# A change to a kernel

A Trainium2 kernel in raw Bass. Each change is traced through the code before it is run; then its result is given, and at the end why.

## The inputs

The reference program's inputs, by name, type and shape:

~~~text
L0_attn_x: float32 [4, 1024, 128]
L0_attn_in_proj_w: float32 [512, 128]
L0_attn_A_log: float32 [256, 16]
L0_attn_B_mat: float32 [256, 16]
L0_attn_C_mat: float32 [256, 16]
L0_attn_out_proj_w: float32 [128, 256]
L0_attn_ln_w: float32 [128]
L0_attn_ln_b: float32 [128]
L0_ffn_gate_w: float32 [128, 8]
L0_ffn_gate_b: float32 [8]
L0_ffn_w1: float32 [8, 128, 256]
L0_ffn_b1: float32 [8, 256]
L0_ffn_w2: float32 [8, 256, 128]
L0_ffn_b2: float32 [8, 128]
L1_attn_Wq: float32 [8, 128, 128]
L1_attn_Wk: float32 [8, 128, 128]
L1_attn_Wv: float32 [8, 128, 128]
L1_ffn_router_w: float32 [64, 128]
L1_ffn_correction_bias: float32 [64]
L1_ffn_up_w: float32 [64, 128, 64]
L1_ffn_down_w: float32 [64, 64, 128]
L1_ffn_shared_up_w: float32 [128, 256]
L1_ffn_shared_down_w: float32 [256, 128]
L2_attn_in_proj_w: float32 [512, 128]
L2_attn_conv_w: float32 [256, 1, 4]
L2_attn_conv_b: float32 [256]
L2_attn_x_proj_w: float32 [33, 256]
L2_attn_A_log: float32 [16]
L2_attn_D: float32 [256]
L2_attn_out_proj_w: float32 [128, 256]
L2_ffn_router_w: float32 [8, 128]
L2_ffn_W1: float32 [8, 128, 512]
L2_ffn_b1: float32 [8, 512]
L2_ffn_W2: float32 [8, 512, 128]
L2_ffn_b2: float32 [8, 128]
L3_attn_W_qkvb: float32 [3088, 128]
L3_attn_W_o: float32 [128, 1024]
L3_attn_ln_g: float32 [128]
L3_attn_ln_b: float32 [128]
L3_ffn_gate_w: float32 [128, 8]
L3_ffn_experts: float32 [8, 128, 128]
~~~

## The kernel

This version passes the check below. Parts that the changes do not touch are left out, as marked.

~~~python
import concourse.bass as bass
from concourse import mybir
from contextlib import ExitStack
F32 = mybir.dt.float32
BF16 = mybir.dt.bfloat16
U32 = mybir.dt.uint32
ALU = mybir.AluOpType
ACT = mybir.ActivationFunctionType
AX = mybir.AxisListType
P = 128
BATCH, SEQ, C = 4, 1024, 128
T = BATCH * SEQ
NT = T // P
# ... lines 14 to 19 left out
class Chain:
    def __init__(self, eng, sem, base=0):
        self.eng, self.sem, self.base, self.n = eng, sem, base, 0
    def link(self, ins):
        self.n += 1
        ins.then_inc(self.sem, 1)
        self.eng.wait_ge(self.sem, self.base + self.n)
def bcast(ap, n):
    return ap.unsqueeze(len(ap.shape)).to_broadcast(list(ap.shape) + [n])
class Stage:
    def __init__(self, nc, name):
        self.nc, self.name, self.ctx, self.sems = nc, name, ExitStack(), []
    def __enter__(self):
        return self
    def __exit__(self, *a):
        self.ctx.close()
        self.nc.clear_and_free_semaphores(self.sems)
        self.nc.all_engine_barrier()
    def sb(self, name, shape, dt=F32):
        return self.ctx.enter_context(self.nc.sbuf_tensor(f"{self.name}_{name}", shape, dt))
    def ps(self, name, shape=(P, 512), dt=F32):
        return self.ctx.enter_context(self.nc.psum_tensor(f"{self.name}_{name}", list(shape), dt))
    def sem(self, name):
        self.sems.append(self.nc.alloc_semaphore(f"{self.name}_{name}"))
        return self.sems[-1]
class Norm:
    def __init__(self, nc, s, X, XN, XT, ident, banks):
        self.nc, self.X, self.XN, self.XT, self.ident, self.banks = nc, X, XN, XT, ident, banks
# ... lines 48 to 100 left out
def mixer_and_top2(nc, X, XN, XT, ident, x_dram, in_proj_w, A_log, B_mat, C_mat, out_proj_w, ln_w, ln_b, gate_w, gate_b, w1, b1, w2, b2):
    DI, DS = B_mat.shape
# ... lines 103 to 107 left out
    HT = H // P
    NH = E * HT
# ... lines 110 to 114 left out
    LAST_TURN, NORM_IN, PROJECT, MIXED, GATES, STD, TURN_IN, LOGITS, EXP, REACH, SPREAD_W = 1, 2, 4, 9, 10, 13, 15, 18, 21, 20, 27
# ... lines 116 to 130 left out
    with Stage(nc, "mix") as s:
# ... lines 132 to 143 left out
        S, G = (s.sb(n, [P, NSEG, SEQ]) for n in ("S", "G"))
# ... lines 145 to 164 left out
        lg, ex, rank, tmp = (s.sb(n, [P, TPB, E]) for n in ("lg", "ex", "rank", "tmp"))
# ... lines 166 to 171 left out
        pj, po, ph = ([s.ps(f"{n}{k}") for k in range(2)] for n in ("pj", "po", "ph"))
        acc, tr = s.ps("acc"), s.ps("tr")
        w_in, c_in, w_mm, w_copied, exp_ready, pj_mm, pj_used, scanned, y_ready = (s.sem(n) for n in (
            "w_in", "c_in", "w_mm", "w_copied", "exp_ready", "pj_mm", "pj_used", "scanned", "y_ready"))
        reach_ready, most_ready, out_mm, x_added, ch, fix, apart = (s.sem(n) for n in (
# ... lines 177 to 187 left out
        with nc.Block() as block:
# ... lines 189 to 220 left out
            def _(pe):
# ... lines 222 to 318 left out
                for k in range(CT):
                    last = nc.tensor.transpose(pj[1][:, k * P:(k + 1) * P], wo[:, k * P:(k + 1) * P], ident[:])
# ... lines 321 to 488 left out
            def _(dve):
                c = Chain(dve, ch)
                tt, ts, stt, redu = nc.vector.tensor_tensor, nc.vector.tensor_scalar, nc.vector.scalar_tensor_tensor, nc.vector.tensor_reduce
                def correct(b, k, d):
# ... lines 493 to 496 left out
                    L = limS[:].rearrange("p k d -> p (k d)")[:, bass.ds(n, 1)]
# ... lines 498 to 511 left out
                def reaches(b):
                    dve.sem_inc(scanned, 1)
                    c.link(redu(mx[:], S[:], AX.X, ALU.max, apply_absolute_value=True))
                    for dr in range(2):
                        last = tt(reach[:, dr * CT:(dr + 1) * CT], absB[:], mx[:, dr * CT:(dr + 1) * CT].to_broadcast([P, CT, DS]), ALU.mult)
# ... lines 517 to 621 left out
                for d in range(DS):
                    last = nc.vector.memset(bit[:, :, d:d + 1], float(1 << d))
# ... lines 624 to 654 left out
def relu_attention(nc, X, XN, XT, ident, Wq, Wk, Wv):
# ... lines 656 to 662 left out
    with Stage(nc, "attn") as s:
# ... lines 664 to 686 left out
        with nc.Block() as block:
            @block.sync
            def _(sp):
                for dst, src in ((wq, Wq), (wk, Wk), (wv, Wv)):
                    sp.dma_start(dst[:], src.rearrange("h e d -> e h d")).then_inc(w_in, 16)
# ... lines 692 to 709 left out
            def _(pe):
                pe.wait_ge(w_in, 48)
                for h in range(H):
                    nc.tensor.matmul(sc[h // 4][:, (h % 4) * C:(h % 4 + 1) * C], wq[:, h], wk[:, h], start=True, stop=True)
                    last = nc.tensor.transpose(sc[2 + h // 4][:, (h % 4) * C:(h % 4 + 1) * C], wv[:, h], ident[:])
# ... lines 715 to 820 left out
def moe_grouped(nc, X, XN, XT, ident, router_w, bias, up_w, down_w, shared_up, shared_down):
    E, I = router_w.shape[0], up_w.shape[2]
    G, TOPG, K = 8, 4, 8
# ... lines 824 to 836 left out
    with Stage(nc, "grp") as s:
# ... lines 838 to 846 left out
        m1, m2, cnt, rank, tmp = (s.sb(n, [P, TPG, G]) for n in ("m1", "m2", "cnt", "rank", "tmp"))
# ... lines 848 to 855 left out
        ph, lx, po, tr = ([s.ps(f"{n}{k}") for k in range(2)] for n in ("ph", "lx", "po", "tr"))
# ... lines 857 to 859 left out
        up_mm, relu_done, sq_done, h_done, down_mm, o_copied, tr_mm, x_added, ch = (s.sem(n) for n in (
# ... lines 861 to 864 left out
        with nc.Block() as block:
# ... lines 866 to 889 left out
            def _(pool):
                nc.gpsimd.memset(reset[:], 1.0).then_inc(made, 1)
                pool.wait_ge(made, 1)
                nc.gpsimd.memset(reset[:, :, 0:1], 0.0).then_inc(made, 1)
# ... lines 894 to 998 left out
            def _(dve):
# ... lines 1000 to 1003 left out
                def flat(a):
                    return a[:].rearrange("p t g -> p (t g)")
# ... lines 1006 to 1093 left out
def selective_scan(nc, X, XN, XT, ident, in_proj_w, conv_w, conv_b, x_proj_w, A_log, D, out_proj_w):
    DI, TAPS = conv_w.shape[0], conv_w.shape[2]
    CT = DI // P
    N = A_log.shape[0]
    PAD = TAPS - 1
    L = 64
# ... lines 1100 to 1103 left out
    ROW = 1 + 2 * N
    with Stage(nc, "ssm") as s:
# ... lines 1106 to 1118 left out
        after = s.sb("after", [P, P])
# ... lines 1120 to 1150 left out
        G = s.sb("G", [P, 2, GROUP])
# ... lines 1152 to 1156 left out
        acc = s.ps("acc")
# ... lines 1158 to 1167 left out
        E_ready, EB_ready, bc_mm, G_ready, sum_mm, Mt_ready, y_mm, y_ready, out_mm, x_added, ch, ach = (s.sem(n) for n in (
# ... lines 1169 to 1173 left out
        with nc.Block() as block:
            @block.sync
            def _(sp):
                sp.dma_start(wi[:], in_proj_w.rearrange("(k p) c -> p k c", p=P)).then_inc(w_in, 16)
                sp.dma_start(wx[:], x_proj_w).then_inc(w_in, 16)
                sp.dma_start(wo[:], out_proj_w).then_inc(w_in, 16)
                sp.dma_start(cw[:], conv_w.rearrange("(k p) a t -> p k (a t)", p=P)).then_inc(c_in, 16)
                sp.dma_start(cbias[:], conv_b.rearrange("(k p) -> p k", p=P)).then_inc(c_in, 16)
                sp.dma_start(Ds[:], D.rearrange("(k p) -> p k", p=P)).then_inc(c_in, 16)
                sp.dma_start(negA[:], A_log.rearrange("(a n) -> a n", a=1).to_broadcast([P, N])).then_inc(c_in, 16)
                for k in range(P // N):
                    sp.dma_start(negArow[k * N:(k + 1) * N], A_log.rearrange("(n a) -> n a", a=1)).then_inc(c_in, 16)
            @block.gpsimd
            def _(pool):
# ... lines 1188 to 1211 left out
                for part in range(3):
                    pool.wait_ge(made, 19 + 4 * part)
                    for h in range(HALF):
                        base = -(h * 4 * N + part * N)
                        nc.gpsimd.affine_select(out=selC[:, :, h * L:(h + 1) * L], in_=selC[:, :, h * L:(h + 1) * L], compare_op=ALU.not_equal, fill=1.0,
                                                base=base, pattern=[[-1, N], [0, L]], channel_multiplier=1).then_inc(made, 1)
                        nc.gpsimd.affine_select(out=selR[:, h], in_=selR[:, h], compare_op=ALU.not_equal, fill=1.0,
                                                base=base, pattern=[[0, P // N], [-1, N]], channel_multiplier=1).then_inc(made, 1)
# ... lines 1220 to 1242 left out
            def _(pe):
# ... lines 1244 to 1246 left out
                for k in range(CT):
                    nc.tensor.transpose(pj[1][:, k * P:(k + 1) * P], wo[:, k * P:(k + 1) * P], ident[:])
                    last = nc.tensor.transpose(sm[:, k * P:k * P + ROW], wx[:, k * P:(k + 1) * P], ident[0:ROW, 0:ROW])
# ... lines 1250 to 1255 left out
                def project(b):
                    for n in range(8):
# ... lines 1258 to 1263 left out
                        at = b * SEQ + half * GROUP
# ... lines 1265 to 1468 left out
            def _(dve):
# ... lines 1470 to 1546 left out
                def mask(b):
# ... lines 1548 to 1550 left out
                    tt(Mt[:].rearrange("p i (h t) -> p i h t", h=HALF), acc[:].rearrange("p (i t) -> p i t", t=L).unsqueeze(2).to_broadcast([P, TPB, HALF, L]),
                       le[:].rearrange("p (h t) -> p h t", h=HALF).unsqueeze(1).to_broadcast([P, TPB, HALF, L]), ALU.mult).then_inc(Mt_ready, 1)
                def back(b):
                    par = b % 2
                    for k in range(CT):
                        for g in range(2):
                            m = b * 4 + k * 2 + g
                            at = slice(g * GROUP, (g + 1) * GROUP)
                            dve.wait_ge(y_mm, m + 1)
                            stt(yt[:, k, at], xc[:, par, k, at], Ds[:, k:k + 1], tp[g][:], ALU.mult, ALU.add).then_inc(yt_half, 1)
# ... lines 1561 to 1563 left out
                    for half in range(2):
                        t0 = b * TPB + half * TPG
                        tt(X[:, t0:t0 + TPG], pj[half][:].rearrange("p (t c) -> p t c", c=C), X[:, t0:t0 + TPG], ALU.add).then_inc(x_added, 1)
# ... lines 1567 to 1578 left out
def capacity_route(nc, X, XN, XT, ident, router_w, idx, rows, capacity, prefetch):
    E = router_w.shape[0]
    with Stage(nc, "route") as s:
        rw = s.sb("rw", [E, C])
        rwT = s.sb("rwT", [P, E])
        lg, ex, rank, tmp, hot = (s.sb(n, [P, NT, E]) for n in ("lg", "ex", "rank", "tmp", "hot"))
        hot16 = s.sb("hot16", [P, NT, E], BF16)
        red, prob, keep = (s.sb(n, [P, NT, 1]) for n in ("red", "prob", "keep"))
        pb = s.sb("pb", [P, T])
        before = s.sb("before", [P, P])
# ... lines 1589 to 1607 left out
        ahead_ready, cnt_mm, cnt_ready, cntT_mm, ch = (s.sem(n) for n in (
# ... lines 1609 to 1611 left out
        with nc.Block() as block:
            @block.sync
            def _(sp):
                sp.dma_start(rw[:], router_w).then_inc(rw_in, 16)
                prefetch(sp)
            @block.gpsimd
            def _(pool):
                nc.gpsimd.memset(steep[:], 100.0).then_inc(steep_made, 1)
                nc.gpsimd.memset(before[:], LEAST).then_inc(made, 1)
                nc.gpsimd.iota(number[:], pattern=[[P, NT]], base=(E - 1) * capacity, channel_multiplier=1).then_inc(made, 1)
                for e in range(E):
                    nc.gpsimd.memset(first[:, e:e + 1], float((e - 1) * capacity)).then_inc(made, 1)
                pool.wait_ge(made, 2 + E)
                nc.gpsimd.affine_select(out=before[:], in_=before[:], compare_op=ALU.is_gt, fill=0.0, base=0,
                                        pattern=[[1, P]], channel_multiplier=-1).then_inc(made, 1)
            @block.tensor
            def _(pe):
# ... lines 1629 to 1642 left out
                for i in range(NT):
# ... lines 1644 to 1646 left out
                    nc.tensor.transpose(bank[2 + g % 2][:, k * P:(k + 1) * P], prob[:, i].to_broadcast([P, P]), ident[:]).then_inc(pb_mm, 1)
# ... lines 1648 to 1663 left out
            def _(act):
# ... lines 1665 to 1674 left out
                for g in range(NG):
                    act.wait_ge(pb_mm, TPG * (g + 1))
                    nc.scalar.activation(pb[:, g * GROUP:(g + 1) * GROUP], bank[2 + g % 2][:], ACT.Copy).then_inc(pb_ready, 1)
                act.wait_ge(steep_made, 1)
                act.wait_ge(pb_ready, NG)
                for n, i in enumerate(ON_ACT):
# ... lines 1681 to 1684 left out
                    nc.scalar.activation(sign[:], pb[:], ACT.Sign, bias=prob[:, i], scale=-1.0).then_inc(sign_ready, 1)
# ... lines 1686 to 1696 left out
            def _(dve):
# ... lines 1698 to 1703 left out
                tt(lg[:], lg[:], red[:].to_broadcast([P, NT, E]), ALU.subtract).then_inc(shifted, 1)
                dve.wait_ge(exp_ready, 1)
                c.link(redu(red[:], ex[:], AX.X, ALU.add))
                nc.vector.reciprocal(prob[:], red[:]).then_inc(prob_ready, 1)
# ... lines 1708 to 1715 left out
                for i in range(NT):
                    a, b, p_i, to = i * P, (i + 1) * P, prob[:, i], ahead_of(i)
                    if i in ON_ACT:
                        wait_free(dve, i, ON_ACT)
                        stt(to[:, a:b], pb[:, a:b], p_i, before[:], ALU.subtract, ALU.is_lt).then_inc(diag_ready, 1)
# ... lines 1721 to 1726 left out
                    stt(to[:, a:b], pb[:, a:b], p_i, before[:], ALU.subtract, ALU.is_lt).then_inc(ahead_ready, 1)
# ... lines 1728 to 1741 left out
def moe_capacity(nc, X, XN, XT, ident, router_w, W1, b1, W2, b2):
    E, F = W1.shape[0], W1.shape[2]
    KT = F // P
    CAP = -(-T * 5 // (E * 4))
    TPE = CAP // P
    ROWS = (E - 1) * CAP
# ... lines 1748 to 1750 left out
    UNITS = [(0, g * TPG, TPG) for g in range(NG)]
# ... lines 1752 to 1754 left out
    with Stage(nc, "cap") as s:
# ... lines 1756 to 1764 left out
        def prefetch(sp):
            sp.dma_start(w1[:], W1.rearrange("e c f -> c e f")).then_inc(w_in, 16)
# ... lines 1767 to 1770 left out
            sp.dma_start(xs_dram[0:ROWS].rearrange("(a p) c -> p a c", p=P), zero[:]).then_inc(cleared, 16)
        with nc.Block() as block:
            @block.gpsimd
            def _(pool):
                nc.gpsimd.memset(zero[:], 0.0).then_inc(zeroed, 1)
                nc.gpsimd.iota(unused[:], pattern=[[P, (E - 1) * TPE]], base=T, channel_multiplier=1).then_inc(zeroed, 1)
                pool.wait_ge(zeroed, 2)
                nc.gpsimd.tensor_copy(zero[:, :, C], unused[:]).then_inc(zeroed, 1)
        capacity_route(nc, X, XN, XT, ident, router_w, idx, rows, CAP, prefetch)
        with Stage(nc, "experts") as s1:
# ... lines 1781 to 1794 left out
            def wait_stored(eng, U):
                if U < ND:
                    eng.wait_ge(stored[U % 4], 16 * (U // 4 + 1))
                else:
                    eng.wait_ge(put[U % 4], 16 * sum(n for V, (e, a, n) in enumerate(UNITS[:U + 1]) if V >= ND and V % 4 == U % 4))
            with nc.Block() as block:
                @block.gpsimd
                def _(pool):
                    pool.wait_ge(cleared, 16)
                    for i in range(NT):
                        nc.gpsimd.indirect_dma_start(xs_dram, bass.IndirectOffsetOnAxis(ap=idx[:, i:i + 1], axis=0), rows[:, i], None).then_inc(sent, 16)
                    pool.wait_ge(sent, 16 * NT)
                    for U in range(ND - 4, ND):
                        wait_stored(pool, U)
                    for U in range(ND, NU):
                        e, a, n = UNITS[U]
                        pool.wait_ge(place_ready, e)
                        pool.wait_ge(yo_ready, U + 1)
                        for t in range(n):
                            nc.gpsimd.indirect_dma_start(y_dram, bass.IndirectOffsetOnAxis(ap=place[:, e - 1, a + t:a + t + 1], axis=0),
                                                         yo[:, U % 4, t], None).then_inc(put[U % 4], 16)
                @block.sync
                def _(sp):
# ... lines 1818 to 1822 left out
                    def store(U):
                        e, a, n = UNITS[U]
                        r0 = a * P
                        sp.wait_ge(yo_ready, U + 1)
                        sp.dma_start(y_dram[r0:r0 + n * P].rearrange("(a p) c -> p a c", p=P), yo[:, U % 4, 0:n]).then_inc(stored[U % 4], 16)
# ... lines 1828 to 1837 left out
                    for g in range(NG):
                        r0 = g * GROUP
                        sp.dma_start(XN[:, g * TPG:(g + 1) * TPG], y_dram[r0:r0 + GROUP].rearrange("(a p) c -> p a c", p=P)).then_inc(back_in[g], 16)
# ... lines 1841 to 1892 left out
                def _(act):
                    act.wait_ge(w_in, 64)
                    for U, (e, a, n) in enumerate(UNITS):
                        for k in range(KT):
                            act.wait_ge(up_mm, U * KT + k + 1)
                            if k == 0 and U >= 2:
                                act.wait_ge(dn_mm, U - 1)
                            nc.scalar.activation(h[:, U % 2, k, 0:n * P], up[k % 2][:, 0:n * P], ACT.Relu,
                                                 bias=b1s[:, e * KT + k:e * KT + k + 1]).then_inc(relu_done, 1)
                        act.wait_ge(dn_mm, U + 1)
                        if U >= 2:
                            act.wait_ge(bk_mm, U - 1)
                        nc.scalar.activation(yT[:, U % 2, 0:n * P], dn[U % 2][:, 0:n * P], ACT.Identity, bias=b2s[:, e:e + 1]).then_inc(yT_ready, 1)
# ... lines 1906 to 1934 left out
def delta_rule(nc, X, XN, XT, ident, W_qkvb, W_o, ln_g, ln_b, gate_w, gates):
    S = BATCH
    D_ = 64
    NH = W_o.shape[1] // D_
    F = 2 * D_
    XP = D_ + 2
    JT = SEQ // P
    HQ = 4
    HD = NH * D_
    EPS = 1e-5
    SCALE = 1.0 / D_ ** 0.5
    UNIT_ROW = (0, 8, 13, 7)
    GROUPS, where = [], {}
    for s_ in range(S):
# ... lines 1949 to 1955 left out
    NORM = 16
    ROWS = NORM + 2 * S
    with Stage(nc, "delta") as s:
        wE = s.sb("wE", [P, 2, NH, XP])
        wv = s.sb("wv", [P, HD])
        wbT = s.sb("wbT", [P, NH])
        dots = s.sb("dots", [P, ROWS, JT, NH])
        h_dram = nc.dram_tensor("delta_h", [P, NT, C], F32).ap()
        h_out, h_in = s.sem("h_out"), s.sem("h_in")
        woT = s.sb("woT", [P, HD // P, C])
        with Stage(nc, "wload") as s1:
# ... lines 1967 to 1976 left out
            with nc.Block() as block:
                @block.sync
                def _(sp):
                    for part in range(3):
                        for h2 in range(2):
                            src = rows[:, part * D_:(part + 1) * D_, :].rearrange("(a g) o m -> g o a m", g=2)[h2]
                            sp.dma_start(wn[h2 * D_:(h2 + 1) * D_, part], src).then_inc(w_in, 16)
                    sp.dma_start(wbn[:], rows[:, 3 * D_, :]).then_inc(w_in, 16)
                    sp.dma_start(wo_n[:], W_o).then_inc(w_in, 16)
                    sp.dma_start(offset[:], ln_b.rearrange("(a c) -> a c", a=1).to_broadcast([P, C])).then_inc(offset_in, 16)
                    sp.wait_ge(norm.xn_ready, NT)
                    sp.dma_start(h_dram, XN[:]).then_inc(h_out, 16)
                @block.tensor
                def _(pe):
                    pe.wait_ge(w_in, 128)
                    for part in range(3):
                        for a in range(NCH):
                            last = nc.tensor.transpose(pw[part * 2 + a // 4][:, (a % 4) * P:(a % 4 + 1) * P], wn[:, part, a], ident[:])
                    nc.tensor.transpose(pw[6][:, 0:NH], wbn[:], ident[0:NH, 0:NH]).then_inc(w_mm, 1)
                    for a in range(NCH):
                        if a == 4:
                            pe.wait_ge(w_copied, 7)
                        last = nc.tensor.transpose(pw[7 if a < 4 else 0][:, (a % 4) * P:(a % 4 + 1) * P], wo_n[:, a * P:(a + 1) * P], ident[:])
                        if a % 4 == 3:
                            last.then_inc(w_mm, 1)
                    for g in range(NG):
                        norm.turn(pe, g)
                @block.scalar
                def _(act):
# ... lines 2006 to 2016 left out
                    nc.scalar.activation(wbT[:], pw[6][:, 0:NH], ACT.Copy).then_inc(w_copied, 1)
# ... lines 2018 to 2024 left out
                def _(dve):
                    norm.vector(dve)
                @block.gpsimd
                def _(pool):
                    pool.wait_ge(offset_in, 16)
                    for g in range(NG):
                        pool.wait_ge(norm.xn_ready, (g + 1) * TPG)
                        x = X[:, g * TPG:(g + 1) * TPG]
                        nc.gpsimd.tensor_tensor(x, x, offset[:].unsqueeze(1).to_broadcast([P, TPG, C]), ALU.add).then_inc(x_moved, 1)
                    pool.wait_ge(x_moved, NG)
        XTj = XT[:].rearrange("p (t j n) -> p t j n", t=S, j=JT)
        with Stage(nc, "dots") as s1:
# ... lines 2037 to 2043 left out
            UNITS = [(hq, rows) for hq in range(2) for rows in (FOLDED, SUMMED)]
            NU = len(UNITS)
            PB = 3
            ON_VECTOR = (3, 2)
# ... lines 2048 to 2059 left out
            def product(I, u, p):
                hq, rows = UNITS[u]
                s_, r0, i0, n = rows[p]
                hs = slice(hq * HQ, (hq + 1) * HQ)
                a0 = 2 * s_ + 1 + i0
                key = g[:, I % 2, 2 * s_:2 * s_ + 1, hs].to_broadcast([P, n, HQ, F])
# ... lines 2066 to 2075 left out
            with nc.Block() as block:
                @block.gpsimd
                def _(pool):
                    pool.wait_ge(h_out, 16)
                    for I in range(NI):
                        for u, p in PARTS:
                            s_, r0, i0, n = UNITS[u][1][p]
                            pool.wait_ge(g_ready, NF * I + 2 * s_ + 1 + i0 + n)
                            if p == 0:
                                wait_slot(pool, I, u)
                            dst, a, key = product(I, u, p)
                            nc.gpsimd.tensor_tensor(dst, a, key, ALU.mult).then_inc(pp_ready, 1)
# ... lines 2088 to 2122 left out
                def _(act):
# ... lines 2124 to 2131 left out
                    def clip(I, u, p):
                        wait_product(act, I, u, p)
                        s_, r0, i0, n = UNITS[u][1][p]
                        v_ = slot[(I * NU + u) % SLOTS][:, r0 + i0:r0 + i0 + n].rearrange("p n h f -> p (n h f)")
                        nc.scalar.activation(v_, v_, ACT.Relu).then_inc(relu_done, 1)
                    def sums(I, u, p):
# ... lines 2138 to 2142 left out
                        s_, r0, i0, n = rows[p]
                        for r in range(r0 + i0, r0 + i0 + n):
                            for h in range(HQ):
                                h0 = hh * HH + hq * HQ + h
                                v_ = slot[(I * NU + u) % SLOTS][:, r, h]
                                ins = nc.scalar.activation(v_, v_, ACT.Relu, accum_out=dots[:, 8 + r, j, h0:h0 + 1])
                        if p == 2:
                            ins.then_inc(summed, 1)
                    def keep_key(I):
                        hq, rows = UNITS[ON_VECTOR[0]]
                        s_ = rows[ON_VECTOR[1]][0]
                        act.wait_ge(g_ready, NF * I + 2 * s_ + 1)
                        if I:
                            act.wait_ge(vp_ready, I)
                        nc.scalar.activation(key_p[:].rearrange("p (h f) -> p h f", h=HQ), g[:, I % 2, 2 * s_, hq * HQ:(hq + 1) * HQ], ACT.Copy).then_inc(key_ready, 1)
# ... lines 2158 to 2184 left out
                def _(dve):
# ... lines 2186 to 2203 left out
                    def norms(I):
# ... lines 2205 to 2208 left out
                        redu(dots[:, NORM:NORM + NF, j, hh * HH:(hh + 1) * HH], g[:, I % 2], AX.X, ALU.add, apply_absolute_value=True).then_inc(n_ready, 1)
                    def collect(I, u):
# ... lines 2211 to 2216 left out
                        redu(dots[:, 0:8, j, h0:h0 + HQ], fold[:].rearrange("p (n h f) -> p n h f", h=HQ, f=FW),
# ... lines 2218 to 2221 left out
                    for I in range(NI):
# ... lines 2223 to 2229 left out
                        dst, a, key = product(I, *ON_VECTOR)
                        dve.wait_ge(key_ready, I + 1)
                        tt(dst, a, key_p[:].rearrange("p (a h f) -> p a h f", a=1, h=HQ).to_broadcast(list(a.shape)), ALU.mult).then_inc(vp_ready, 1)
                        norms(I + 1)
                    collect(NI - 1, 2)
# ... lines 2235 to 2330 stand in the diff
            lT = s1.sb("lT", [P, 2, HD // P, P])
            pv = [s1.ps(f"pv{k}") for k in range(2)]
            pt = [[s1.ps(f"pt{k}{h}") for h in range(2)] for k in range(2)]
            po, tr = s1.ps("po"), s1.ps("tr")
# ... lines 2335 to 2341 left out
            logits = po[:, GROUP - NT * E:].rearrange("p (i e) -> p i e", e=E)
            gw_in, logits_mm = s1.sem("gw_in"), s1.sem("logits_mm")
            affine_in, consts, diag_ready, ach, turned, xnT_ready, y_mm, y_taken, xt_ready, fch = (s1.sem(n) for n in (
                "affine_in", "consts", "diag_ready", "act_chain", "turned", "xnT_ready", "y_mm", "y_taken", "xt_ready", "factor_chain"))
            std_ready, factors_ready, normed = ([s1.sem(f"{n}{k}") for k in range(2)] for n in ("std_ready", "factors_ready", "normed"))
            NN = JT * S
            LAST = NN + 9
            STATS, NORM, TURN, GAIN, NORM_2, TURN_2, GATES = 4, 7, 8, 9, 11, 12, 13
            def due(n, at):
                j, k = divmod(n - at, S)
                return j if k == 0 and 0 <= j < JT else None
            v_mm, v_ready, acc_first, part_ready, added, acc_ready, t_mm, lT_ready, out_mm, x_done = (s1.sem(n) for n in (
                "v_mm", "v_ready", "acc_first", "part_ready", "added", "acc_ready", "t_mm", "lT_ready", "out_mm", "x_done"))
            NPART = S * (S - 1) // 2
            with nc.Block() as block:
                @block.tensor
                def _(pe):
# ... lines 2359 to 2366 left out
                    def sums(j, t):
# ... lines 2368 to 2371 left out
                        for a in range(HD // P):
                            ins = nc.tensor.transpose(pt[t % 2][a // 4][:, (a % 4) * P:(a % 4 + 1) * P],
                                                      acc[:, n % 2].rearrange("p h d -> p (h d)")[:, a * P:(a + 1) * P], ident[:])
                        ins.then_inc(t_mm, 1)
                    def gate(n):
                        j = due(n, GATES)
# ... lines 2378 to 2382 left out
                    def project(n):
# ... lines 2384 to 2394 left out
                        for a in range(HD // P):
                            nc.tensor.matmul(po[:, 0:C], lT[:, n % 2, a], woT[:, a], start=(a == 0), stop=False)
                        nc.tensor.matmul(po[:, 0:C], ident[:], XN[:, t * JT + j], start=False, stop=True).then_inc(out_mm, 1)
# ... lines 2398 to 2401 left out
                    def late(n):
                        j = due(n, TURN_2)
# ... lines 2404 to 2407 left out
                        j = due(n, TURN)
# ... lines 2409 to 2412 left out
                        j = due(n, GAIN)
                        if j is not None:
                            pe.wait_ge(xnT_ready, j + 1)
                            for t in range(S):
                                y = tr[:, t * P:(t + 1) * P]
# ... lines 2418 to 2423 stand in the diff
                    pe.wait_ge(diag_ready, 1)
                    pe.wait_ge(gw_in, 16)
                    for j in range(JT):
                        for t in range(S):
# ... lines 2428 to 2435 left out
                def _(act):
# ... lines 2437 to 2444 left out
                    def finish(n):
# ... lines 2446 to 2449 left out
                        nc.scalar.activation(XN[:, t * JT + j], po[:, 0:C], ACT.Copy, accum_out=total[:, 0, t:t + 1]).then_inc(x_done, 1)
                    def statistics(j, second, src):
                        c.link(nc.scalar.activation(negm[:, second], total[:, second], ACT.Copy, scale=-1.0 / C))
                        for t in range(S):
                            ins = nc.scalar.activation(square[:, t], src[:, t * JT + j], ACT.Square, bias=negm[:, second, t:t + 1],
                                                       accum_out=spread[:, second, t:t + 1])
                        c.link(ins)
                        nc.scalar.activation(dev[:, second], spread[:, second], ACT.Sqrt, bias=eps[:], scale=1.0 / C).then_inc(std_ready[second], 1)
                    def normalise(j, second, src):
                        act.wait_ge(factors_ready[second], j + 1)
                        for t in range(S):
                            ins = nc.scalar.activation(XN[:, t * JT + j], src[:, t * JT + j], ACT.Identity,
                                                       bias=move[:, second, t:t + 1], scale=rstd[:, second, t:t + 1])
                        ins.then_inc(normed[second], 1)
                    def late(n):
                        j = due(n, NORM_2)
                        if j is not None:
                            normalise(j, 1, X)
                        j = due(n, TURN_2)
                        if j is not None:
                            act.wait_ge(turned, 2 * j + 2)
                            nc.scalar.activation(XTj[:, :, j], tr[:].rearrange("p (t n) -> p t n", t=S), ACT.Copy).then_inc(xt_ready, 1)
                        j = due(n, STATS)
                        if j is not None:
                            act.wait_ge(x_done, S * (j + 1))
                            statistics(j, 0, XN)
                        j = due(n, NORM)
                        if j is not None:
                            normalise(j, 0, XN)
                        j = due(n, TURN)
                        if j is not None:
                            act.wait_ge(turned, 2 * j + 1)
                            nc.scalar.activation(xnT[:], tr[:], ACT.Copy).then_inc(xnT_ready, 1)
                        j = due(n, GAIN)
                        if j is not None:
                            act.wait_ge(y_mm, j + 1)
                            for t in range(S):
                                ins = nc.scalar.activation(X[:, t * JT + j], tr[:, t * P:(t + 1) * P], ACT.Copy, accum_out=total[:, 1, t:t + 1])
                            ins.then_inc(y_taken, 1)
# ... lines 2489 to 2494 stand in the diff
                    for j in range(JT):
                        for t in range(S):
                            n = j * S + t
                            act.wait_ge(t_mm, n + 1)
# ... lines 2499 to 2505 left out
                            late(n)
                    for n in range(NN, LAST + S):
                        finish(n - 1)
                        late(n)
# ... lines 2510 to 2515 stand in the diff
                def _(pool):
                    nc.gpsimd.memset(eps[:], LN_EPS).then_inc(consts, 1)
                @block.vector
                def _(dve):
                    tt = nc.vector.tensor_tensor
                    def factors(n):
                        for second, at in enumerate((NORM, NORM_2)):
                            j = due(n, at)
                            if j is not None:
# ... lines 2525 to 2530 stand in the diff
                    for j in range(JT):
                        for t in range(S):
                            n = j * S + t
# ... lines 2534 to 2536 left out
                            ins = tt(acc[:, n % 2], v[:, j % 2, 0], bcast(alpha[:, t, 0, j], D_), ALU.mult)
# ... lines 2538 to 2540 left out
                            for r in range(1, t + 1):
                                tt(part[:, r - 1], v[:, j % 2, r], bcast(alpha[:, t, r, j], D_), ALU.mult).then_inc(part_ready, 1)
                            for r in range(1, t + 1):
# ... lines 2544 to 2549 left out
                                ins = tt(acc[:, n % 2], acc[:, n % 2], part[:, r - 1], ALU.add)
# ... lines 2551 to 2556 left out
def sinkhorn_places(nc, ident, v, chosen, place, order_b, number, experts, w, w_in):
# ... lines 2558 to 2561 left out
    ROWS = BATCH * E
    EIGHT = 8
    with Stage(nc, "sink") as s:
# ... lines 2565 to 2570 left out
        left = s.sb("left", [ROWS, 2, SEQ])
        best = s.sb("best", [ROWS, TAKEN])
        spot = s.sb("spot", [ROWS, TAKEN], U32)
        spot_f = s.sb("spot_f", [ROWS, TAKEN])
        vt = [s.ps(f"vt{h}") for h in range(2)]
        sums_, ct = s.ps("sums"), s.ps("chosenT")
        made, own_ready, sums_mm, vt_mm, left_ready, spot_ready, chosen_mm = (s.sem(n) for n in (
            "made", "own_ready", "sums_mm", "vt_mm", "left_ready", "spot_ready", "chosen_mm"))
        best_ready, vp_ready, chosen_ready, ch = (s.sem(n) for n in ("best_ready", "vp_ready", "chosen_ready", "vector_chain"))
        with nc.Block() as block:
            @block.sync
            def _(sp):
                sp.dma_start(w[:], experts.rearrange("e c f -> c e f")).then_inc(w_in, 16)
            @block.gpsimd
            def _(pool):
                nc.gpsimd.memset(ones[:], 1.0).then_inc(made, 1)
                for e in range(E):
                    nc.gpsimd.memset(number[:, e:e + 1], e + 1.0).then_inc(made, 1)
            @block.tensor
            def _(pe):
                pe.wait_ge(made, 1)
                for it in range(ITERS):
                    pe.wait_ge(own_ready, it + 1)
                    nc.tensor.matmul(sums_[:, 0:ROWS], ones[:], own_sum[:].rearrange("p b e -> p (b e)"), start=True, stop=True).then_inc(sums_mm, 1)
                pe.wait_ge(vp_ready, 1)
                for t in range(TPB):
                    ins = nc.tensor.transpose(vt[t // TPG][0:ROWS, (t % TPG) * P:(t % TPG + 1) * P], vp[:, t].rearrange("p b e -> p (b e)"), ident[:])
                    if t % TPG == TPG - 1:
                        ins.then_inc(vt_mm, 1)
                pe.wait_ge(spot_ready, 1)
                nc.tensor.transpose(ct[:, 0:ROWS], spot_f[:], ident[0:ROWS, 0:ROWS]).then_inc(chosen_mm, 1)
            @block.scalar
            def _(act):
                for h in range(2):
                    act.wait_ge(vt_mm, h + 1)
                    nc.scalar.activation(left[:, 0, h * GROUP:(h + 1) * GROUP], vt[h][0:ROWS, :], ACT.Copy).then_inc(left_ready, 1)
            @block.vector
            def _(dve):
                c = Chain(dve, ch)
                tt, ts, redu = nc.vector.tensor_tensor, nc.vector.tensor_scalar, nc.vector.tensor_reduce
                v4 = v[:].rearrange("p (b t) e -> p b t e", b=BATCH)
                for it in range(ITERS):
                    redu(own_sum[:], v[:].rearrange("p (b t) e -> p b e t", b=BATCH), AX.X, ALU.add).then_inc(own_ready, 1)
                    dve.wait_ge(sums_mm, it + 1)
                    c.link(nc.vector.reciprocal(col[:], sums_[:, 0:ROWS].rearrange("p (b e) -> p b e", e=E)))
                    c.link(tt(v4, v4, col[:].unsqueeze(2).to_broadcast([P, BATCH, TPB, E]), ALU.mult))
                    c.link(redu(row[:], v[:], AX.X, ALU.add))
                    c.link(nc.vector.reciprocal(row[:], row[:]))
# ... lines 2619 to 2621 left out
                c.link(nc.vector.tensor_tensor_scan(place[:], ones[:, 0:1].to_broadcast([P, SEQ]), ones[:, 0:1].to_broadcast([P, SEQ]),
# ... lines 2623 to 2638 left out
                nc.vector.tensor_copy(chosen[:], ct[:, 0:ROWS]).then_inc(chosen_ready, 1)
                dve.wait_ge(chosen_ready, 1)
def sinkhorn_experts(nc, X, XN, XT, ident, out_dram, v, experts):
    E = experts.shape[0]
    EPB = GROUP // C
    SETS = 3
    TPB = SEQ // P
    ROWS = BATCH * E
# ... lines 2647 to 2649 left out
    with Stage(nc, "exp") as s:
        w = s.sb("w", [P, E, C])
        w_in = s.sem("w_in")
        chosen = s.sb("chosen", [P, ROWS])
# ... lines 2654 to 2660 left out
        key, taken = (s.sb(n, [P, NT, E]) for n in ("key", "taken"))
        rowm = s.sb("rowm", [P, NT, 1])
        rk = s.ps("rank")
        po = [[s.ps(f"po{k}{h}") for h in range(E // EPB)] for k in range(SETS)]
        out_mm, vec_added, part_ready, pool_added, ch, fold, x_out, hit_ready, rank_mm, coef_ready = (s.sem(n) for n in (
            "out_mm", "vec_added", "part_ready", "pool_added", "vector_chain", "fold", "x_out", "hit_ready", "rank_mm", "coef_ready"))
        with nc.Block() as block:
            @block.sync
            def _(sp):
                for g in range(NG):
                    sp.wait_ge(vec_added, (g + 1) * TPG // 2)
                    sp.wait_ge(pool_added, (g + 1) * TPG // 2)
                    sp.dma_start(out_dram[:, g * TPG:(g + 1) * TPG], X[:, g * TPG:(g + 1) * TPG]).then_inc(x_out, 16)
                sp.wait_ge(x_out, 16 * NG)
# ... lines 2675 to 2707 left out
            def _(act):
                for k in range(NT // 2):
                    i = 2 * k + 1
                    act.wait_ge(coef_ready, i // TPB + 1)
                    act.wait_ge(out_mm, i + 1)
                    if k >= 2:
                        act.wait_ge(pool_added, k - 1)
                    for e in range(E):
                        ins = nc.scalar.activation(part[:, k % 2, e * C:(e + 1) * C], po[i % SETS][e // EPB][:, (e % EPB) * C:(e % EPB + 1) * C],
                                                   ACT.Identity, scale=coef[:, i, e:e + 1])
                    ins.then_inc(part_ready, 1)
            @block.gpsimd
            def _(pool):
                c = Chain(pool, fold)
                for k in range(NT // 2):
                    i = 2 * k + 1
                    pool.wait_ge(part_ready, k + 1)
                    w_ = E * C // 2
                    while w_ >= C:
                        c.link(nc.gpsimd.tensor_tensor(part[:, k % 2, 0:w_], part[:, k % 2, 0:w_], part[:, k % 2, w_:2 * w_], ALU.add))
                        w_ //= 2
                    nc.gpsimd.tensor_tensor(X[:, i], X[:, i], part[:, k % 2, 0:C], ALU.add).then_inc(pool_added, 1)
            @block.vector
            def _(dve):
# ... lines 2732 to 2738 left out
                def coefficients(b):
# ... lines 2740 to 2748 left out
                    tt(coef[:, own], key[:, own], v[:, own], ALU.mult).then_inc(coef_ready, 1)
# ... lines 2750 to 2772 left out
        XN = s.sb("xn", [P, NT, C])
        XT = s.sb("xt", [P, T])
# ... lines 2775 to 2781 left out
            def _(pool):
                nc.gpsimd.memset(ident[:], 0.0).then_inc(made, 1)
                pool.wait_ge(made, 1)
                nc.gpsimd.affine_select(out=ident[:], in_=ident[:], compare_op=ALU.not_equal, fill=1.0, base=0,
                                        pattern=[[-1, P]], channel_multiplier=1).then_inc(made, 1)
                pool.wait_ge(made, 2)
# ... lines 2788 to 2817 left out
~~~

## The check

Each version is built for the chip and then run in the instruction-level simulator with its race detector on. The run must end, and the outputs must be finite and agree with the reference within bounds. A version can fail by a data race, a semaphore race, a deadlock, NaN or inf, wrong values, a read of memory that it has not written, or a refusal by the build. The simulator fills memory that was never written with NaN and refuses most reads of bytes that still belong to an earlier tile.

## Change 1, to the kernel above

~~~diff
--- before.py
+++ after.py
@@ -2235,96 +2235,12 @@
                     dve.wait_ge(d_ready, 2 * NI)
                     dve.wait_ge(n_ready, NI)
         alpha = s.sb("alpha", [P, S, S, JT, NH])
-        with Stage(nc, "alg") as s1:
+        with Stage(nc, "out") as s1:
             W1 = JT * NH
-            beta = s1.sb("beta", [P, S, W1])
-            kd = s1.sb("kd", [P, S, W1])
-            den = s1.sb("den", [P, S, W1])
+            beta, kd, den = (s1.sb(n, [P, S, W1]) for n in ("beta", "kd", "den"))
             m = s1.sb("m", [P, S, S, W1])
-            tmp = s1.sb("tmp", [P, W1])
-            acc = s1.sb("acc", [P, W1])
-            pb = s1.ps("pb")
-            b_mm, b_ready, ch = s1.sem("b_mm"), s1.sem("b_ready"), s1.sem("vector_chain")
-            with nc.Block() as block:
-                @block.sync
-                def _(sp):
-                    sp.dma_start(XN[:], h_dram).then_inc(h_in, 16)
-                @block.tensor
-                def _(pe):
-                    for i in range(NT):
-                        last = nc.tensor.matmul(pb[:, i * NH:(i + 1) * NH], XT[:, i * P:(i + 1) * P], wbT[:], start=True, stop=True)
-                    last.then_inc(b_mm, 1)
-                @block.scalar
-                def _(act):
-                    act.wait_ge(b_mm, 1)
-                    nc.scalar.activation(beta[:].rearrange("p t w -> p (t w)"), pb[:], ACT.Sigmoid).then_inc(b_ready, 1)
-                @block.vector
-                def _(dve):
-                    c = Chain(dve, ch)
-                    tt, ts = nc.vector.tensor_tensor, nc.vector.tensor_scalar
-                    dve.wait_ge(b_ready, 1)
-                    c.link(nc.vector.memset(alpha[:], 0.0))
-                    def d(*key):
-                        return dots[:, where[key]].rearrange("p j h -> p (j h)")
-                    def mul(out, a, b):
-                        c.link(tt(out, a, b, ALU.mult))
-                    def add(out, a, b):
-                        c.link(tt(out, a, b, ALU.add))
-                    rows_ = dots[:, NORM:ROWS].rearrange("p t j h -> p (t j h)")
-                    c.link(nc.vector.reciprocal(rows_, rows_))
-                    def flat(rows_):
-                        return rows_.rearrange("p t j h -> p t (j h)")
-                    def scale_groups(of_queries, of_keys, keys):
-                        for step in range(2):
-                            for t0, n, s_, isq, r0 in GROUPS:
-                                rows_ = flat(dots[:, r0:r0 + 2 * n - 1:2])
-                                by = (of_queries if isq else of_keys)[:, t0:t0 + n] if step == 0 else keys[:, s_:s_ + 1].to_broadcast([P, n, W1])
-                                ins = tt(rows_, rows_, by, ALU.mult)
-                                ins.then_inc(ch, 1)
-                            c.n += len(GROUPS)
-                            dve.wait_ge(ch, c.base + c.n)
-                    nk = flat(dots[:, NORM:ROWS:2])
-                    nq = flat(dots[:, NORM + 1:ROWS:2])
-                    scale_groups(nq, nk, nk)
-                    c.link(nc.vector.memset(kd[:, 0], 1.0))
-                    for t in range(1, S):
-                        if t == 1:
-                            c.link(nc.vector.tensor_copy(kd[:, 1], d("k", 1, 0)))
-                        else:
-                            add(kd[:, t], d("k", t, 0), d("k", t, 1))
-                            if t == 3:
-                                add(kd[:, t], kd[:, t], d("k", t, 2))
-                    for t in range(S):
-                        if t == 0:
-                            c.link(nc.vector.tensor_copy(den[:, 0], d("q", 0, 0)))
-                        else:
-                            add(den[:, t], d("q", t, 0), d("q", t, 1))
-                            for s_ in range(2, t + 1):
-                                add(den[:, t], den[:, t], d("q", t, s_))
-                    mul(beta[:], beta[:], kd[:])
-                    c.link(ts(kd[:], kd[:], EPS, None, ALU.add))
-                    c.link(nc.vector.reciprocal(kd[:], kd[:]))
-                    c.link(ts(den[:], den[:], EPS, None, ALU.add))
-                    c.link(nc.vector.reciprocal(den[:], den[:]))
-                    c.link(ts(den[:], den[:], SCALE, None, ALU.mult))
-                    scale_groups(den, kd, kd)
-                    for t in range(S):
-                        c.link(nc.vector.tensor_copy(m[:, t, t], beta[:, t]))
-                        for r in range(t):
-                            mul(acc[:], d("k", t, r), m[:, r, r])
-                            for s_ in range(r + 1, t):
-                                mul(tmp[:], d("k", t, s_), m[:, s_, r])
-                                add(acc[:], acc[:], tmp[:])
-                            mul(acc[:], acc[:], beta[:, t])
-                            c.link(ts(m[:, t, r], acc[:], -1.0, None, ALU.mult))
-                    for t in range(S):
-                        for r in range(t + 1):
-                            a = alpha[:, t, r].rearrange("p j h -> p (j h)")
-                            mul(a, d("q", t, r), m[:, r, r])
-                            for s_ in range(r + 1, t + 1):
-                                mul(tmp[:], d("q", t, s_), m[:, s_, r])
-                                add(a, a, tmp[:])
-        with Stage(nc, "out") as s1:
+            tmp, low = s1.sb("tmp", [P, W1]), s1.sb("low", [P, W1])
+            b_mm, b_ready, ch = s1.sem("b_mm"), s1.sem("b_ready"), s1.sem("algebra_chain")
             v = s1.sb("v", [P, 2, S, NH, D_])
             acc = s1.sb("acc", [P, 2, NH, D_])
             part = s1.sb("part", [P, S - 1, NH, D_])
@@ -2418,6 +2334,9 @@
                                 nc.tensor.matmul(y, xnT[:, t * P:(t + 1) * P], diag[:], start=True, stop=False)
                                 ins = nc.tensor.matmul(y, ident[:], X[:, t * JT + j], start=False, stop=True)
                             ins.then_inc(y_mm, 1)
+                    for i in range(NT):
+                        last = nc.tensor.matmul(po[:, i * NH:(i + 1) * NH], XT[:, i * P:(i + 1) * P], wbT[:], start=True, stop=True)
+                    last.then_inc(b_mm, 1)
                     for t in range(S):
                         values(0, t)
                     pe.wait_ge(h_in, 16)
@@ -2489,6 +2408,8 @@
                             act.wait_ge(y_taken, j + 1)
                             statistics(j, 1, X)
                     c = Chain(act, ach)
+                    act.wait_ge(b_mm, 1)
+                    nc.scalar.activation(beta[:].rearrange("p t w -> p (t w)"), po[:], ACT.Sigmoid).then_inc(b_ready, 1)
                     act.wait_ge(consts, 1)
                     for t in range(S):
                         take(0, t)
@@ -2510,6 +2431,7 @@
                     act.wait_ge(xt_ready, JT)
                 @block.sync
                 def _(sp):
+                    sp.dma_start(XN[:], h_dram).then_inc(h_in, 16)
                     sp.dma_start(gain[:], ln_g.rearrange("(c a) -> c a", a=1)).then_inc(affine_in, 16)
                     sp.dma_start(gw[:], gate_w).then_inc(gw_in, 16)
                 @block.gpsimd
@@ -2525,6 +2447,71 @@
                                 dve.wait_ge(std_ready[second], j + 1)
                                 c.link(nc.vector.reciprocal(rstd[:, second], dev[:, second]))
                                 tt(move[:, second], negm[:, second], rstd[:, second], ALU.mult).then_inc(factors_ready[second], 1)
+                    def algebra():
+                        c = Chain(dve, ch)
+                        ts = nc.vector.tensor_scalar
+                        def d(*key):
+                            return dots[:, where[key]].rearrange("p j h -> p (j h)")
+                        def mul(out, a, b):
+                            c.link(tt(out, a, b, ALU.mult))
+                        def add(out, a, b):
+                            c.link(tt(out, a, b, ALU.add))
+                        rows_ = dots[:, NORM:ROWS].rearrange("p t j h -> p (t j h)")
+                        c.link(nc.vector.reciprocal(rows_, rows_))
+                        def flat(rows_):
+                            return rows_.rearrange("p t j h -> p t (j h)")
+                        def scale_groups(of_queries, of_keys, keys):
+                            for step in range(2):
+                                for t0, n, s_, isq, r0 in GROUPS:
+                                    rows_ = flat(dots[:, r0:r0 + 2 * n - 1:2])
+                                    by = (of_queries if isq else of_keys)[:, t0:t0 + n] if step == 0 else keys[:, s_:s_ + 1].to_broadcast([P, n, W1])
+                                    ins = tt(rows_, rows_, by, ALU.mult)
+                                    ins.then_inc(ch, 1)
+                                c.n += len(GROUPS)
+                                dve.wait_ge(ch, c.base + c.n)
+                        nk = flat(dots[:, NORM:ROWS:2])
+                        nq = flat(dots[:, NORM + 1:ROWS:2])
+                        scale_groups(nq, nk, nk)
+                        c.link(nc.vector.memset(kd[:, 0], 1.0))
+                        for t in range(1, S):
+                            if t == 1:
+                                c.link(nc.vector.tensor_copy(kd[:, 1], d("k", 1, 0)))
+                            else:
+                                add(kd[:, t], d("k", t, 0), d("k", t, 1))
+                                if t == 3:
+                                    add(kd[:, t], kd[:, t], d("k", t, 2))
+                        for t in range(S):
+                            if t == 0:
+                                c.link(nc.vector.tensor_copy(den[:, 0], d("q", 0, 0)))
+                            else:
+                                add(den[:, t], d("q", t, 0), d("q", t, 1))
+                                for s_ in range(2, t + 1):
+                                    add(den[:, t], den[:, t], d("q", t, s_))
+                        dve.wait_ge(b_ready, 1)
+                        mul(beta[:], beta[:], kd[:])
+                        c.link(ts(kd[:], kd[:], EPS, None, ALU.add))
+                        c.link(nc.vector.reciprocal(kd[:], kd[:]))
+                        c.link(ts(den[:], den[:], EPS, None, ALU.add))
+                        c.link(nc.vector.reciprocal(den[:], den[:]))
+                        c.link(ts(den[:], den[:], SCALE, None, ALU.mult))
+                        scale_groups(den, kd, kd)
+                        for t in range(S):
+                            c.link(nc.vector.tensor_copy(m[:, t, t], beta[:, t]))
+                            for r in range(t):
+                                mul(low[:], d("k", t, r), m[:, r, r])
+                                for s_ in range(r + 1, t):
+                                    mul(tmp[:], d("k", t, s_), m[:, s_, r])
+                                    add(low[:], low[:], tmp[:])
+                                mul(low[:], low[:], beta[:, t])
+                                c.link(ts(m[:, t, r], low[:], -1.0, None, ALU.mult))
+                        for t in range(S):
+                            for r in range(t + 1):
+                                a = alpha[:, t, r].rearrange("p j h -> p (j h)")
+                                mul(a, d("q", t, r), m[:, r, r])
+                                for s_ in range(r + 1, t + 1):
+                                    mul(tmp[:], d("q", t, s_), m[:, s_, r])
+                                    add(a, a, tmp[:])
+                    algebra()
                     c = Chain(dve, fch)
                     dve.wait_ge(affine_in, 16)
                     nc.vector.tensor_scalar(diag[:], ident[:], gain[:], None, ALU.mult).then_inc(diag_ready, 1)
~~~

### Trace

1. The hunks in order.
 - Stage "alg" goes, with `pb`, its block and `memset(alpha[:], 0.0)`. Stage "out" gains `beta, kd, den, m, tmp, low`, and semaphores `b_mm, b_ready, ch`.
 - PE: 32 matmuls into `po`, then `b_mm`, ahead of `values(0, t)`.
 - ACT: a wait on `b_mm`, then Sigmoid from `po` to `beta`, then `b_ready`.
 - SP: the `XN` load from `h_dram`, with `h_in`, moves in.
 - DVE: `algebra()` runs before the factor chain. It uses `dots`, `where`, `GROUPS`, `NORM`, `ROWS`, `alpha`.

2. Sizes. `W1 = JT * NH` and beta's flat S*W1 must equal the 512 columns of `po`, so NH = 16 and W1 = 128. The additions are three of 2048 B, `m` 8192 B, and two of 512 B: 15360 B per partition. Visible large tensors are X, XN, XT (49152), wE, wv, wbT, dots, woT, alpha (37184) and v, acc, part, lT (61440). With the additions this is about 163 KB. The omitted tiles would have to exceed 40 KB to matter, and nothing printed suggests that. PSUM: pv 2, pt 4, po and tr make 8 banks, unchanged for this stage.

3. Does `po` get overwritten before Sigmoid reads it? PE writes columns i*16 to i*16+15 for i = 0..31, each a single `start=True, stop=True` matmul. The Trainium skill (PSUM) says `first_mm` clears bits and not data, so earlier columns survive. ACT waits `b_mm` 1, set by the last matmul. The later writers of `po` are `project` and the gate. Project consumes `lT`, made from transposes of `acc`, which DVE forms only after `algebra()` has waited `b_ready`. Any true data order to `project` therefore passes through the Sigmoid. That closes, subject to the omitted `acc_ready` and `lT_ready` waits.

4. Is `XN` loaded before use? SP issues the load first in its block; PE keeps `pe.wait_ge(h_in, 16)` before its main loop and reads XN in `project`. ACT's XN write in `finish` follows PE's read through `out_mm`. The store to `h_dram` was waited for by `pool.wait_ge(h_out, 16)` in the "dots" stage. Closed.

5. Is the dropped zeroing of `alpha` missed? The readers are `alpha[:, t, 0, j]` and `alpha[:, t, r, j]` for r in 1..t. `algebra` writes every (t, r) with r <= t, beginning with `mul(a, ...)`, which overwrites. Entries above the diagonal are not read in the printed lines.

6. Are the names in `algebra()` bound to the values they had in "alg"? `S`, `EPS`, `SCALE`, `where` and `GROUPS` show no rebinding in the printed lines. `NORM` does. The function sets `NORM = 16` and `ROWS = NORM + 2 * S` = 24. Stage "out" then executes `STATS, NORM, TURN, GAIN, NORM_2, TURN_2, GATES = 4, 7, 8, 9, 11, 12, 13` before `with nc.Block()`. It is one local of `delta_rule`, shared by the nested functions. `algebra()` therefore sees NORM = 7 and ROWS = 24.

7. Effects. `rows_ = dots[:, NORM:ROWS]` is rows 7..23, 17 rows in place of 8, so product rows 7..15 are inverted too. `nk = flat(dots[:, NORM:ROWS:2])` is rows 7, 9, ..., 23. `nq = flat(dots[:, NORM + 1:ROWS:2])` is rows 8, 10, ..., 22. The norms in 16..23 are no longer where the algebra looks for them. Slices `[:, t0:t0 + n]` with t0 + n <= 4 still exist in both, so shapes agree and the build has no complaint.

8. Do the groups in one `scale_groups` step now touch each other's rows? The step issues every group with only `ins.then_inc(ch, 1)`, and waits once after the loop. That was sound while `by` came from rows 16..23 in step 0 and step 1 of the first call. The group list's code is omitted, but `UNIT_ROW = (0, 8, 13, 7)` together with `r0:r0 + 2 * n - 1:2` fits key 0 with seven rows 0..6, key 1 with five rows 8..12, key 2 with rows 13..15, and key 3 with row 7: 16 rows, queries and keys alternating.
 - Key 1 queries (t0 = 1, n = 3) write rows 8, 10, 12.
 - Key 2 queries (t0 = 2, n = 2) write 13, 15 and take `by` from nq rows 12, 14. Row 12 is written by the former group, with no wait between.
 - Key 2's key group writes row 14; key 3's query (t0 = 3) writes row 7 and reads nq row 14.
 - Step 1: `keys[:, s_:s_ + 1]` is row 7 + 2*s_, so 7, 9, 11, 13, again rows that groups of the same step write.

9. Does the DVE queue order these? The Trainium skill's vector page warns that a same-engine read after write with no semaphore can read stale data and that the DRAIN does not make it safe. The kernel's own `Chain` waits after each dependent DVE instruction for that reason. So row 12 written and row 12 read inside one step is an unordered pair. The exact order of `GROUPS` is omitted, but either order leaves an overlapping read and write unfenced, and across both steps several such pairs exist.

10. Other effects of the same cause: even with strict order the numbers are wrong, since rows 7..15 are inverted and the scaling uses products instead of norms. The inverted rows are sums of Relu products, normally positive, so infinity is possible but not shown.

11. Weighing. The reuse of `po`, the XN load and the dropped memset close. The rebinding of `NORM` from 16 to 7 is met on every schedule. It gives wrong values at the end, and earlier, while `scale_groups` runs, overlapping unfenced accesses to `dots` rows. The detector would meet the overlap before outputs are compared, so the forecast is a data race, with wrong values as the runner-up.

Verdict before the run: it fails with a data race (chance of passing: 3 in 100).

### Result

The version produced NaN or inf.

~~~text
NonfiniteError: delta_dots has 1 nonfinite elements, 0.002034505208333333%
~~~

## Trying a fix

Step 6 found it: `NORM` is 7 inside `algebra()`. The message's `delta_dots` holds the products that step 7 shows inverted. One element at 0.002034505208333333% means 49152 elements, 128 partitions by three rows of 128, likely a `scale_groups` operand with n = 3.

~~~diff
--- before.py
+++ after.py
@@ -2238,4 +2238,5 @@
         with Stage(nc, "out") as s1:
             W1 = JT * NH
+            FIRST_NORM = NORM
             beta, kd, den = (s1.sb(n, [P, S, W1]) for n in ("beta", "kd", "den"))
             m = s1.sb("m", [P, S, S, W1])
@@ -2457,5 +2458,5 @@
                         def add(out, a, b):
                             c.link(tt(out, a, b, ALU.add))
-                        rows_ = dots[:, NORM:ROWS].rearrange("p t j h -> p (t j h)")
+                        rows_ = dots[:, FIRST_NORM:ROWS].rearrange("p t j h -> p (t j h)")
                         c.link(nc.vector.reciprocal(rows_, rows_))
                         def flat(rows_):
@@ -2470,6 +2471,6 @@
                                 c.n += len(GROUPS)
                                 dve.wait_ge(ch, c.base + c.n)
-                        nk = flat(dots[:, NORM:ROWS:2])
-                        nq = flat(dots[:, NORM + 1:ROWS:2])
+                        nk = flat(dots[:, FIRST_NORM:ROWS:2])
+                        nq = flat(dots[:, FIRST_NORM + 1:ROWS:2])
                         scale_groups(nq, nk, nk)
                         c.link(nc.vector.memset(kd[:, 0], 1.0))
~~~

The value 16 is saved before the schedule tuple rebinds `NORM`, so only rows 16 to 23 are inverted, and the scaling factors no longer overlap the rows being scaled. The schedule keeps its 7 at every use. No memory or semaphore is added. What remains is a second fault in the merged stage, around `po`, `XN` or a name bound in left-out lines; steps 3 to 5 make that unlikely. Chance of passing: 90 in 100.

The patched version passed the check.

The pass bears out the cause: with only the three slices in `algebra()` starting again at rows 16, 16 and 17, the run stays finite and within bounds. It does not show which instruction met the nonfinite element; n = 3 rests on the left-out code of `GROUPS`. The patch cures the fault, adds no order and gives up no part of the change. The patched version was not run on a chip.

## Why change 1 failed

Nested functions share one binding of each local of `delta_rule` and read it when they are traced, not where the name was first set. This is Python's rule for closures, not a rule of the chip. Before the change the whole "alg" block was traced ahead of the stage tuple, which protected its slices. A chip would be harmed too: the instructions themselves address the wrong rows (not run).

The trace in hindsight. The cause was reached in steps 6 and 7; the ranking in step 11 was wrong. It held that "The detector would meet the overlap before outputs are compared", but the run stopped at a nonfinite value in `delta_dots`, an on-chip tensor and not an output, so comparing a race only with the final outputs left out a third stop. Step 10 set infinity aside as "possible but not shown", without asking what inverting Relu sums in rows 7 to 15 and multiplying them together does in fp32. The printed chain of a reciprocal followed by two multiplications in `scale_groups` showed a path to infinity, by a zero sum or by overflow, though whether it is taken depends on data.

The overlap in steps 8 and 9, such as row 12 written and then read through `nq`, follows from the same rebinding. The message reports no race there, and whether the detector would flag it is not shown. The patched version lacks this overlap, because its `nk` and `nq` take rows 16 to 23, outside the product rows.

To carry over. When code moves from one stage into a later one of the same Python function, check each name it uses for a rebinding between the old place and the point where the moved code is now called. If a wrong row range feeds a reciprocal, weigh an infinity in an intermediate tensor as well as wrong final values.
